# Row-index computation for the look-ahead embedding gather on the Pool engine: its position in the tile and its synchronisation

A Trainium2 kernel in raw Bass, reviewed for correctness before it was run.

## The reference

~~~python
import numpy as np
import jax
import jax.numpy as jnp
def _softmax(x, axis=-1):
    return jax.nn.softmax(x, axis=axis)
def _gelu(x):
    return jax.nn.gelu(x, approximate=True)
def _silu(x):
    return jax.nn.silu(x)
def _sigmoid(x):
    return jax.nn.sigmoid(x)
def _layernorm(x, axis=-1, eps=1e-05):
    m = jnp.mean(x, axis=axis, keepdims=True)
    v = jnp.var(x, axis=axis, keepdims=True)
    return (x - m) / jnp.sqrt(v + eps)
def _scatter_add(tgt, idx, src, axis=0):
    return tgt.at[idx].add(src)
def _segment_sum(src, seg, n):
    return jax.ops.segment_sum(src, seg, n)
kernel_name = 'mk_dlrm_tower_d1_rec_r8_4e91fe'
def setup_inputs(seed: int=0):
    np.random.seed(seed)
    _w = jnp.asarray
    def _rec_inputs():
        import jax
        import jax.numpy as jnp
        _tk = jax.random.key(seed)
        dense_ctx = jax.random.normal(jax.random.fold_in(_tk, 190), (512, 16), jnp.float32)
        ids = jnp.stack([jax.random.randint(jax.random.fold_in(_tk, 200 + f), (512,), 0, v, jnp.int32) for f, v in enumerate([125000, 1250, 1000, 1000, 1250, 12500, 12500, 1250, 1000, 1250, 1000, 1000, 1000, 12500, 12500, 1000, 1000, 1250, 12500, 125000, 1250, 1250, 12500, 12500, 125000, 1000, 1000, 1250, 12500, 125000, 1250, 1250, 12500, 125000, 125000, 12500, 125000, 125000, 1000])], axis=1)
        tbl_0 = 0.05 * jax.random.normal(jax.random.fold_in(_tk, 500 + 0), (125000, 16), jnp.float32)
        tbl_1 = 0.05 * jax.random.normal(jax.random.fold_in(_tk, 500 + 1), (1250, 16), jnp.float32)
        tbl_2 = 0.05 * jax.random.normal(jax.random.fold_in(_tk, 500 + 2), (1000, 16), jnp.float32)
        tbl_3 = 0.05 * jax.random.normal(jax.random.fold_in(_tk, 500 + 3), (1000, 16), jnp.float32)
        tbl_4 = 0.05 * jax.random.normal(jax.random.fold_in(_tk, 500 + 4), (1250, 16), jnp.float32)
        tbl_5 = 0.05 * jax.random.normal(jax.random.fold_in(_tk, 500 + 5), (12500, 16), jnp.float32)
        tbl_6 = 0.05 * jax.random.normal(jax.random.fold_in(_tk, 500 + 6), (12500, 16), jnp.float32)
        tbl_7 = 0.05 * jax.random.normal(jax.random.fold_in(_tk, 500 + 7), (1250, 16), jnp.float32)
        tbl_8 = 0.05 * jax.random.normal(jax.random.fold_in(_tk, 500 + 8), (1000, 16), jnp.float32)
        tbl_9 = 0.05 * jax.random.normal(jax.random.fold_in(_tk, 500 + 9), (1250, 16), jnp.float32)
        tbl_10 = 0.05 * jax.random.normal(jax.random.fold_in(_tk, 500 + 10), (1000, 16), jnp.float32)
        tbl_11 = 0.05 * jax.random.normal(jax.random.fold_in(_tk, 500 + 11), (1000, 16), jnp.float32)
        tbl_12 = 0.05 * jax.random.normal(jax.random.fold_in(_tk, 500 + 12), (1000, 16), jnp.float32)
        tbl_13 = 0.05 * jax.random.normal(jax.random.fold_in(_tk, 500 + 13), (12500, 16), jnp.float32)
        tbl_14 = 0.05 * jax.random.normal(jax.random.fold_in(_tk, 500 + 14), (12500, 16), jnp.float32)
        tbl_15 = 0.05 * jax.random.normal(jax.random.fold_in(_tk, 500 + 15), (1000, 16), jnp.float32)
        tbl_16 = 0.05 * jax.random.normal(jax.random.fold_in(_tk, 500 + 16), (1000, 16), jnp.float32)
        tbl_17 = 0.05 * jax.random.normal(jax.random.fold_in(_tk, 500 + 17), (1250, 16), jnp.float32)
        tbl_18 = 0.05 * jax.random.normal(jax.random.fold_in(_tk, 500 + 18), (12500, 16), jnp.float32)
        tbl_19 = 0.05 * jax.random.normal(jax.random.fold_in(_tk, 500 + 19), (125000, 16), jnp.float32)
        tbl_20 = 0.05 * jax.random.normal(jax.random.fold_in(_tk, 500 + 20), (1250, 16), jnp.float32)
        tbl_21 = 0.05 * jax.random.normal(jax.random.fold_in(_tk, 500 + 21), (1250, 16), jnp.float32)
        tbl_22 = 0.05 * jax.random.normal(jax.random.fold_in(_tk, 500 + 22), (12500, 16), jnp.float32)
        tbl_23 = 0.05 * jax.random.normal(jax.random.fold_in(_tk, 500 + 23), (12500, 16), jnp.float32)
        tbl_24 = 0.05 * jax.random.normal(jax.random.fold_in(_tk, 500 + 24), (125000, 16), jnp.float32)
        tbl_25 = 0.05 * jax.random.normal(jax.random.fold_in(_tk, 500 + 25), (1000, 16), jnp.float32)
        tbl_26 = 0.05 * jax.random.normal(jax.random.fold_in(_tk, 500 + 26), (1000, 16), jnp.float32)
        tbl_27 = 0.05 * jax.random.normal(jax.random.fold_in(_tk, 500 + 27), (1250, 16), jnp.float32)
        tbl_28 = 0.05 * jax.random.normal(jax.random.fold_in(_tk, 500 + 28), (12500, 16), jnp.float32)
        tbl_29 = 0.05 * jax.random.normal(jax.random.fold_in(_tk, 500 + 29), (125000, 16), jnp.float32)
        tbl_30 = 0.05 * jax.random.normal(jax.random.fold_in(_tk, 500 + 30), (1250, 16), jnp.float32)
        tbl_31 = 0.05 * jax.random.normal(jax.random.fold_in(_tk, 500 + 31), (1250, 16), jnp.float32)
        tbl_32 = 0.05 * jax.random.normal(jax.random.fold_in(_tk, 500 + 32), (12500, 16), jnp.float32)
        tbl_33 = 0.05 * jax.random.normal(jax.random.fold_in(_tk, 500 + 33), (125000, 16), jnp.float32)
        tbl_34 = 0.05 * jax.random.normal(jax.random.fold_in(_tk, 500 + 34), (125000, 16), jnp.float32)
        tbl_35 = 0.05 * jax.random.normal(jax.random.fold_in(_tk, 500 + 35), (12500, 16), jnp.float32)
        tbl_36 = 0.05 * jax.random.normal(jax.random.fold_in(_tk, 500 + 36), (125000, 16), jnp.float32)
        tbl_37 = 0.05 * jax.random.normal(jax.random.fold_in(_tk, 500 + 37), (125000, 16), jnp.float32)
        tbl_38 = 0.05 * jax.random.normal(jax.random.fold_in(_tk, 500 + 38), (1000, 16), jnp.float32)
        _rk = jax.random.fold_in(_tk, 7)
        W_top1 = 0.05 * jax.random.normal(jax.random.fold_in(_tk, 801), (400, 512), jnp.float32)
        W_top2 = 0.0441942 * jax.random.normal(jax.random.fold_in(_tk, 802), (512, 256), jnp.float32)
        W_top3 = 0.0625 * jax.random.normal(jax.random.fold_in(_tk, 803), (256, 1), jnp.float32)
        b_top1 = jnp.zeros((512,), jnp.float32)
        b_top2 = jnp.zeros((256,), jnp.float32)
        return (dense_ctx, ids, tbl_0, tbl_1, tbl_2, tbl_3, tbl_4, tbl_5, tbl_6, tbl_7, tbl_8, tbl_9, tbl_10, tbl_11, tbl_12, tbl_13, tbl_14, tbl_15, tbl_16, tbl_17, tbl_18, tbl_19, tbl_20, tbl_21, tbl_22, tbl_23, tbl_24, tbl_25, tbl_26, tbl_27, tbl_28, tbl_29, tbl_30, tbl_31, tbl_32, tbl_33, tbl_34, tbl_35, tbl_36, tbl_37, tbl_38, W_top1, b_top1, W_top2, b_top2, W_top3)
    dense_ctx, ids, tbl_0, tbl_1, tbl_2, tbl_3, tbl_4, tbl_5, tbl_6, tbl_7, tbl_8, tbl_9, tbl_10, tbl_11, tbl_12, tbl_13, tbl_14, tbl_15, tbl_16, tbl_17, tbl_18, tbl_19, tbl_20, tbl_21, tbl_22, tbl_23, tbl_24, tbl_25, tbl_26, tbl_27, tbl_28, tbl_29, tbl_30, tbl_31, tbl_32, tbl_33, tbl_34, tbl_35, tbl_36, tbl_37, tbl_38, W_top1, b_top1, W_top2, b_top2, W_top3 = _rec_inputs()
    def _L0_rec_setup():
        import jax, jax.numpy as jnp
        import numpy as np
        M_FIELDS = 39
        EMB_D = 16
        UNITS = [128, 128, 128]
        BATCH = 256
        def _cin_forward(x, ws, bs):
            b, m, D = x.shape
            prev = x
            logit = []
            for k in range(len(ws)):
                h = prev.shape[1]
                z = jnp.einsum('bmd,bhd->bdmh', x, prev).reshape(b, D, m * h)
                t = jnp.einsum('bdc,co->bdo', z, ws[k]) + bs[k]
                t = jnp.transpose(t, (0, 2, 1))
                norm = jnp.sqrt(jnp.sum(t * t, axis=(-2, -1), keepdims=True))
                t = t / norm
                logit.append(t)
                prev = t
            return jnp.sum(jnp.concatenate(logit, axis=1), axis=-1)
        key = jax.random.key(seed)
        ks = jax.random.split(key, 4)
        x = jax.random.normal(ks[0], (BATCH, M_FIELDS, EMB_D), dtype=jnp.float32)
        w0 = jax.random.normal(ks[1], (M_FIELDS * M_FIELDS, UNITS[0]), dtype=jnp.float32) * 0.05
        w1 = jax.random.normal(ks[2], (UNITS[0] * M_FIELDS, UNITS[1]), dtype=jnp.float32) * 0.05
        w2 = jax.random.normal(ks[3], (UNITS[1] * M_FIELDS, UNITS[2]), dtype=jnp.float32) * 0.05
        b0 = jnp.zeros((UNITS[0],), dtype=jnp.float32)
        b1 = jnp.zeros((UNITS[1],), dtype=jnp.float32)
        b2 = jnp.zeros((UNITS[2],), dtype=jnp.float32)
        return {'x': x, 'w0': w0, 'w1': w1, 'w2': w2, 'b0': b0, 'b1': b1, 'b2': b2}
    _L0_rec_all = _L0_rec_setup()
    _L0_rec_in = {k: v for k, v in _L0_rec_all.items() if k in ('w0', 'w1', 'w2', 'b0', 'b1', 'b2')}
    del _L0_rec_all
    return {'dense_ctx': dense_ctx, 'ids': ids, 'tbl_0': tbl_0, 'tbl_1': tbl_1, 'tbl_2': tbl_2, 'tbl_3': tbl_3, 'tbl_4': tbl_4, 'tbl_5': tbl_5, 'tbl_6': tbl_6, 'tbl_7': tbl_7, 'tbl_8': tbl_8, 'tbl_9': tbl_9, 'tbl_10': tbl_10, 'tbl_11': tbl_11, 'tbl_12': tbl_12, 'tbl_13': tbl_13, 'tbl_14': tbl_14, 'tbl_15': tbl_15, 'tbl_16': tbl_16, 'tbl_17': tbl_17, 'tbl_18': tbl_18, 'tbl_19': tbl_19, 'tbl_20': tbl_20, 'tbl_21': tbl_21, 'tbl_22': tbl_22, 'tbl_23': tbl_23, 'tbl_24': tbl_24, 'tbl_25': tbl_25, 'tbl_26': tbl_26, 'tbl_27': tbl_27, 'tbl_28': tbl_28, 'tbl_29': tbl_29, 'tbl_30': tbl_30, 'tbl_31': tbl_31, 'tbl_32': tbl_32, 'tbl_33': tbl_33, 'tbl_34': tbl_34, 'tbl_35': tbl_35, 'tbl_36': tbl_36, 'tbl_37': tbl_37, 'tbl_38': tbl_38, 'W_top1': W_top1, 'b_top1': b_top1, 'W_top2': W_top2, 'b_top2': b_top2, 'W_top3': W_top3, 'L0_rec_w0': _L0_rec_in['w0'], 'L0_rec_w1': _L0_rec_in['w1'], 'L0_rec_w2': _L0_rec_in['w2'], 'L0_rec_b0': _L0_rec_in['b0'], 'L0_rec_b1': _L0_rec_in['b1'], 'L0_rec_b2': _L0_rec_in['b2']}
def reference(dense_ctx, ids, tbl_0, tbl_1, tbl_2, tbl_3, tbl_4, tbl_5, tbl_6, tbl_7, tbl_8, tbl_9, tbl_10, tbl_11, tbl_12, tbl_13, tbl_14, tbl_15, tbl_16, tbl_17, tbl_18, tbl_19, tbl_20, tbl_21, tbl_22, tbl_23, tbl_24, tbl_25, tbl_26, tbl_27, tbl_28, tbl_29, tbl_30, tbl_31, tbl_32, tbl_33, tbl_34, tbl_35, tbl_36, tbl_37, tbl_38, W_top1, b_top1, W_top2, b_top2, W_top3, L0_rec_w0, L0_rec_w1, L0_rec_w2, L0_rec_b0, L0_rec_b1, L0_rec_b2):
    import jax
    import jax.numpy as jnp
    def _L0_rec_ref(x, w0, w1, w2, b0, b1, b2):
        import jax, jax.numpy as jnp
        import numpy as np
        M_FIELDS = 39
        EMB_D = 16
        UNITS = [128, 128, 128]
        BATCH = 256
        def _cin_forward(x, ws, bs):
            b, m, D = x.shape
            prev = x
            logit = []
            for k in range(len(ws)):
                h = prev.shape[1]
                z = jnp.einsum('bmd,bhd->bdmh', x, prev).reshape(b, D, m * h)
                t = jnp.einsum('bdc,co->bdo', z, ws[k]) + bs[k]
                t = jnp.transpose(t, (0, 2, 1))
                norm = jnp.sqrt(jnp.sum(t * t, axis=(-2, -1), keepdims=True))
                t = t / norm
                logit.append(t)
                prev = t
            return jnp.sum(jnp.concatenate(logit, axis=1), axis=-1)
        return _cin_forward(x, [w0, w1, w2], [b0, b1, b2])
    e = jnp.stack([tbl_0[ids[:, 0]], tbl_1[ids[:, 1]], tbl_2[ids[:, 2]], tbl_3[ids[:, 3]], tbl_4[ids[:, 4]], tbl_5[ids[:, 5]], tbl_6[ids[:, 6]], tbl_7[ids[:, 7]], tbl_8[ids[:, 8]], tbl_9[ids[:, 9]], tbl_10[ids[:, 10]], tbl_11[ids[:, 11]], tbl_12[ids[:, 12]], tbl_13[ids[:, 13]], tbl_14[ids[:, 14]], tbl_15[ids[:, 15]], tbl_16[ids[:, 16]], tbl_17[ids[:, 17]], tbl_18[ids[:, 18]], tbl_19[ids[:, 19]], tbl_20[ids[:, 20]], tbl_21[ids[:, 21]], tbl_22[ids[:, 22]], tbl_23[ids[:, 23]], tbl_24[ids[:, 24]], tbl_25[ids[:, 25]], tbl_26[ids[:, 26]], tbl_27[ids[:, 27]], tbl_28[ids[:, 28]], tbl_29[ids[:, 29]], tbl_30[ids[:, 30]], tbl_31[ids[:, 31]], tbl_32[ids[:, 32]], tbl_33[ids[:, 33]], tbl_34[ids[:, 34]], tbl_35[ids[:, 35]], tbl_36[ids[:, 36]], tbl_37[ids[:, 37]], tbl_38[ids[:, 38]]], axis=1)
    z = _L0_rec_ref(e, L0_rec_w0, L0_rec_w1, L0_rec_w2, L0_rec_b0, L0_rec_b1, L0_rec_b2)
    z = z.reshape(z.shape[0], -1)
    h = jnp.concatenate([z, dense_ctx], axis=1)
    h = jnp.maximum(h @ W_top1 + b_top1, 0.0)
    h = jnp.maximum(h @ W_top2 + b_top2, 0.0)
    y = h @ W_top3
    return y
_drawn_inputs = setup_inputs
def setup_inputs(seed=0):
    import zlib
    import numpy as np
    out = dict(_drawn_inputs(seed))
    spreads = {'b_top1': (0.0, 0.1),
     'b_top2': (0.0, 0.1),
     'L0_rec_b0': (0.0, 0.1),
     'L0_rec_b1': (0.0, 0.1),
     'L0_rec_b2': (0.0, 0.1)}
    factors = {'tbl_0': 8.0,
     'tbl_1': 8.0,
     'tbl_2': 8.0,
     'tbl_3': 8.0,
     'tbl_4': 8.0,
     'tbl_5': 8.0,
     'tbl_6': 8.0,
     'tbl_7': 8.0,
     'tbl_8': 8.0,
     'tbl_9': 8.0,
     'tbl_10': 8.0,
     'tbl_11': 8.0,
     'tbl_12': 8.0,
     'tbl_13': 8.0,
     'tbl_14': 8.0,
     'tbl_15': 8.0,
     'tbl_16': 8.0,
     'tbl_17': 8.0,
     'tbl_18': 8.0,
     'tbl_19': 8.0,
     'tbl_20': 8.0,
     'tbl_21': 8.0,
     'tbl_22': 8.0,
     'tbl_23': 8.0,
     'tbl_24': 8.0,
     'tbl_25': 8.0,
     'tbl_26': 8.0,
     'tbl_27': 8.0,
     'tbl_28': 8.0,
     'tbl_29': 8.0,
     'tbl_30': 8.0,
     'tbl_31': 8.0,
     'tbl_32': 8.0,
     'tbl_33': 8.0,
     'tbl_34': 8.0,
     'tbl_35': 8.0,
     'tbl_36': 8.0,
     'tbl_37': 8.0,
     'tbl_38': 8.0,
     'L0_rec_w0': 5.899,
     'L0_rec_w1': 8.0,
     'L0_rec_w2': 8.0}
    for name, (base, spread) in spreads.items():
        noise = np.random.default_rng([zlib.crc32(name.encode()), seed]).standard_normal(out[name].shape)
        drawn = base * np.exp(spread * noise) if base else spread * noise
        out[name] = jnp.asarray(drawn.astype(out[name].dtype))
    for name, factor in factors.items():
        out[name] = (out[name] * factor).astype(out[name].dtype)
    return out
~~~

## The kernel before

This version failed with a data race:

~~~text
RaceCondition: Single-core race (core 0)
WRITE(rows_of) without proper synchronization with prior op READ(rows_of) that updates rows_gathered to 176, but this WRITE only waited on rows_gathered >= 160.
Prior Instruction I-92 :  PL DMACopy out=[dt.float32@gathered_set:[[160, 128], [1, 16]]] in=[dt.float32@in_table_set:[[16, 1148500], [1, 16]], dt.int32@rows_of_set:[[10, 128], [1, 1]], R[Pool_last_index_90]] queue=qPoolDynamic mode=Copy oob_is_err=True cce_op=AluOpType.bypass single_packet=False ant_dge_precooked=False  update:S[rows_gathered]+=16
Current Instruction I-140 :  PL TensorTensor out=[dt.int32@rows_of_set:[[10, 128], [1, 10]]] in=[dt.int32@ids_sb_set+20:[[160, 128], [1, 10]], dt.int32@base_sb_set:[[10, 128], [1, 10]]] op=AluOpType.add  update:S[rows_ready]++1
~~~

~~~python
from contextlib import ExitStack
import concourse.bass as bass
from concourse import mybir
ALU = mybir.AluOpType
ACT = mybir.ActivationFunctionType
F32 = mybir.dt.float32
F32R = mybir.dt.float32r
I32 = mybir.dt.int32
AX_X = mybir.AxisListType.X
P = 128
BATCH = 512
FIELDS = 39
EMB = 16
UNITS = 128
LAYERS = 3
TILE_B = 32
TILES = BATCH // TILE_B
N = TILE_B * EMB
GROUP = P // TILE_B
GROUPS = -(-FIELDS // GROUP)
LAST_GROUP = FIELDS - GROUP * (GROUPS - 1)
SHIFTS = FIELDS // 2 + 1
PER_STEP = 3
STEPS0 = -(-SHIFTS // PER_STEP)
SHIFT_OF = [[PER_STEP * k + j + 1 for j in range(PER_STEP)] for k in range(STEPS0 - 1)] + [[SHIFTS - 1, 0]]
WIDE = PER_STEP * FIELDS
NARROW = 2 * FIELDS
XT_ROWS = FIELDS + SHIFTS - 1
CH = 3
CHUNKS = FIELDS // CH
SPLIT_IN = [1 if c % 3 == 2 else 2 for c in range(CHUNKS)] + [0] + [1 if c in (6, 12) else 2 for c in range(1, CHUNKS)]
SPLIT = {k: [CH * c + r for c in range(CHUNKS) for r in range(SPLIT_IN[(k - 1) * CHUNKS + c])] for k in (1, 2)}
WHOLE = {k: [m for m in range(FIELDS) if m not in SPLIT[k]] for k in (1, 2)}
ZSLOTS = 3
USLOTS = 4
ZSTEPS = 2 * CHUNKS
UNITS_BEFORE = [sum(SPLIT_IN[:s]) for s in range(ZSTEPS + 1)]
USTEPS = UNITS_BEFORE[-1]
NORMS = LAYERS * TILES
TOP1, TOP2 = 512, 256
DENSE = 16
def build(nc, ids_in, base_in, table, xt, dense_t, w0a, w0b, ws_in, wf_in, b0, b1, b2,
          wt1, bt1, wt2, bt2, wt3, out):
    ctx = ExitStack()
    with ctx:
        def sb(name, shape, dt=F32):
            return ctx.enter_context(nc.sbuf_tensor(name, shape, dt))
        def pb(name):
            return ctx.enter_context(nc.psum_tensor(name, [P, N], F32))
        def sem(name):
            return ctx.enter_context(nc.semaphore(name))
        ids_sb = sb("ids_sb", [P, TILES * GROUPS], I32)
        base_sb = sb("base_sb", [P, GROUPS], I32)
        rows_of = sb("rows_of", [P, GROUPS], I32)
        gathered = sb("gathered", [P, GROUPS, EMB])
        x3 = sb("x3", [WIDE, N])
        xr = sb("xr", [WIDE, STEPS0, N])
        z0 = xr
        xb = sb("xb", [P, FIELDS, N])
        z = sb("z", [P, ZSLOTS, CH, N])
        zh = sb("zh", [P, USLOTS, N], F32R)
        zl = sb("zl", [P, USLOTS, N], F32R)
        w0_sb = sb("w0_sb", [WIDE, STEPS0, UNITS])
        wf = [None] + [sb(f"w{k}f", [P, len(WHOLE[k]), UNITS]) for k in (1, 2)]
        wh = [None] + [sb(f"w{k}h", [P, len(SPLIT[k]), UNITS], F32R) for k in (1, 2)]
        wl = [None] + [sb(f"w{k}l", [P, len(SPLIT[k]), UNITS], F32R) for k in (1, 2)]
        w0m = z[:, :, :, :].rearrange("p a b n -> p (a b n)")[0:WIDE, 0:STEPS0 * UNITS].rearrange(
            "p (k o) -> p k o", k=STEPS0)
        STAGED = {1: CHUNKS - 8, 2: CHUNKS - 4}
        staged = [None] + [
            xb[:, CH * STAGED[k]:CH * (STAGED[k] + 4), :].rearrange("p m n -> p (m n)")[:, 0:len(SPLIT[k]) * UNITS]
            .rearrange("p (m o) -> p m o", o=UNITS) for k in (1, 2)]
        bias = sb("bias", [P, LAYERS])
        ones = sb("ones", [P, P])
        traw = sb("traw", [P, N])
        sq = sb("sq", [P, N])
        ssum, dsum, root, inv, prod, half, rnorm = (
            sb(name, [P, TILE_B]) for name in ("ssum", "dsum", "root", "inv", "prod", "half", "rnorm"))
        feat = sb("feat", [P, LAYERS, BATCH])
        bt1_sb = sb("bt1_sb", [P, TOP1 // P])
        bt2_sb = sb("bt2_sb", [P, TOP2 // P])
        wt3_sb = sb("wt3_sb", [P, TOP2 // P])
        top = xb[:, :, :].rearrange("p m n -> p (m n)")
        wt1_sb = top[:, 0:LAYERS * TOP1].rearrange("p (k o) -> p k o", k=LAYERS)
        wt1d_sb = top[0:DENSE, LAYERS * TOP1:4 * TOP1]
        wt2_sb = top[:, 4 * TOP1:4 * TOP1 + 4 * TOP2].rearrange("p (k o) -> p k o", k=4)
        dense_sb = top[0:DENSE, 4 * TOP1 + 4 * TOP2:4 * TOP1 + 4 * TOP2 + BATCH]
        h1 = z[:, 0:2, :, :].rearrange("p a b n -> p (a b n)")[:, 0:4 * BATCH].rearrange("p (k b) -> p k b", k=4)
        h2 = z[:, 2, 0:2, :]
        y_sb = traw[0:1, :]
        acc = [pb(f"acc{k}") for k in range(LAYERS)]
        t_ps = [pb("t0_ps"), pb("t1_ps")]
        nrm = pb("nrm")
        ids_loaded = sem("ids_loaded")
        rows_ready = sem("rows_ready")
        rows_gathered = sem("rows_gathered")
        xt_written = sem("xt_written")
        w0a_loaded, w0b_loaded = sem("w0a_loaded"), sem("w0b_loaded")
        staged_loaded = [None, sem("staged1_loaded"), sem("staged2_loaded")]
        wf_loaded = sem("wf_loaded")
        wh_ready, wl_ready = sem("wh_ready"), sem("wl_ready")
        small_loaded = sem("small_loaded")
        w0_ready = sem("w0_ready")
        ones_ready = sem("ones_ready")
        x0_loaded = sem("x0_loaded")
        xb_loaded = [sem(f"xb_loaded{c}") for c in range(CHUNKS)]
        z0_ready = sem("z0_ready")
        acc0_ready = sem("acc0_ready")
        z_ready = sem("z_ready")
        whole_used = sem("whole_used")
        zh_ready, zl_ready = sem("zh_ready"), sem("zl_ready")
        unit_used = sem("unit_used")
        raw_ready = sem("raw_ready")
        ssum_ready = sem("ssum_ready")
        nrm_ready = sem("nrm_ready")
        root_ready = sem("root_ready")
        step_done = sem("step_done")
        t_ready = [sem("t0_ready"), sem("t1_ready")]
        feat_ready = sem("feat_ready")
        top_loaded = sem("top_loaded")
        h1_acc, h1_ready = sem("h1_acc"), sem("h1_ready")
        h2_acc, h2_ready = sem("h2_acc"), sem("h2_ready")
        y_acc, y_ready, y_written = sem("y_acc"), sem("y_ready"), sem("y_written")
        def slot_before(i, s):
            if s >= ZSLOTS:
                return i, s - ZSLOTS
            if isinstance(i, int) and i == 0:
                return None
            return i - 1, max(r for r in range(ZSTEPS) if r % ZSLOTS == s)
        def unit_slot_free(i, u):
            if isinstance(i, int) and i == 0 and u < USLOTS:
                return None
            return USTEPS * i + u - USLOTS + 1
        EVAC_AT, SUMS_AT, ADD_AT, ROOT_AT, NORM_AT = 1, 3, 3, 5, 6
        ADD0_AT = 3
        FIND_AT, GATHER_FROM = 8, UNITS_BEFORE[CHUNKS]
        GATHERS = {GATHER_FROM: range(0, 6)} | {GATHER_FROM + 4 * n: [5 + n] for n in range(1, GROUPS - 5)}
        block = ctx.enter_context(nc.Block())
        @block.gpsimd
        def _(pool):
            nc.gpsimd.memset(ones[:, :], 1.0).then_inc(ones_ready, 1)
            pool.wait_ge(ids_loaded, 32)
            def find_rows(j):
                nc.gpsimd.tensor_tensor(rows_of[:, :], ids_sb[:, bass.ts(j, GROUPS)], base_sb[:, :],
                                        ALU.add).then_inc(rows_ready, 1)
            def gather(g):
                n = P if g < GROUPS - 1 else LAST_GROUP * TILE_B
                nc.gpsimd.indirect_dma_start(
                    gathered[0:n, g, :], None, table[:, :],
                    bass.IndirectOffsetOnAxis(rows_of[0:n, g:g + 1], 0)).then_inc(rows_gathered, 16)
            def tile(i, ahead=True):
                for s in range(ZSTEPS):
                    for r in range(SPLIT_IN[s]):
                        u = UNITS_BEFORE[s] + r
                        if ahead and u == FIND_AT:
                            find_rows(i + 2)
                        if ahead and u == FIND_AT + 1:
                            pool.wait_ge(rows_ready, i + 3)
                        if ahead and u == GATHER_FROM - 1:
                            pool.wait_ge(xt_written, 64 * (i + 2))
                        if ahead and u in GATHERS:
                            for g in GATHERS[u]:
                                gather(g)
                        n = unit_slot_free(i, u)
                        if n is not None:
                            pool.wait_ge(unit_used, n)
                        pool.wait_ge(zh_ready, USTEPS * i + u + 1)
                        nc.gpsimd.tensor_tensor(zl[:, u % USLOTS, :], z[:, s % ZSLOTS, r, :],
                                                zh[:, u % USLOTS, :].bitcast(F32),
                                                ALU.subtract).then_inc(zl_ready, 1)
            find_rows(0)
            pool.wait_ge(rows_ready, 1)
            for g in range(GROUPS):
                gather(g)
            pool.wait_ge(rows_gathered, 16 * GROUPS)
            find_rows(1)
            pool.wait_ge(xt_written, 64)
            pool.wait_ge(rows_ready, 2)
            for g in range(GROUPS):
                gather(g)
            tile(0)
            with pool.Fori(1, TILES - 2) as i:
                tile(i)
            with pool.Fori(TILES - 2, TILES) as i:
                tile(i, ahead=False)
        @block.sync
        def _(sp):
            sp.dma_start(ids_sb[:, :], ids_in).then_inc(ids_loaded, 16)
            sp.dma_start(base_sb[:, :], base_in).then_inc(ids_loaded, 16)
            sp.dma_start(w0m[:, :, :], w0b).then_inc(w0b_loaded, 16)
            sp.dma_start(w0_sb[:, :, :], w0a).then_inc(w0a_loaded, 16)
            def write_fields(j):
                sp.wait_ge(rows_gathered, 16 * GROUPS * (j + 1))
                for first, rows in ((0, FIELDS), (FIELDS, SHIFTS - 1)):
                    full, rest = divmod(rows, GROUP)
                    blk = xt[bass.ds(j, 1), first:first + rows, :].rearrange("a m n -> (a m) n")
                    sp.dma_start(blk[0:full * GROUP, :].rearrange("(g f) (b d) -> (f b) g d", f=GROUP, d=EMB),
                                   gathered[:, 0:full, :]).then_inc(xt_written, 16)
                    sp.dma_start(blk[full * GROUP:rows, :].rearrange("f (b d) -> (f b) d", d=EMB),
                                   gathered[0:rest * TILE_B, full, :]).then_inc(xt_written, 16)
            def load_layer0(i):
                sp.wait_ge(xt_written, 64 * (i + 1))
                blk = xt[bass.ds(i, 1), :, :].rearrange("a m n -> (a m) n")
                for j in range(PER_STEP):
                    sp.dma_start(x3[j * FIELDS:(j + 1) * FIELDS, :], blk[0:FIELDS, :]).then_inc(x0_loaded, 16)
                    src = bass.AP(blk.tensor, blk.offset + (j + 1) * N,
                                  [[N, FIELDS], [PER_STEP * N, STEPS0 - 1], [1, N]])
                    sp.dma_start(xr[j * FIELDS:(j + 1) * FIELDS, 0:STEPS0 - 1, :], src).then_inc(x0_loaded, 16)
                for j, s in enumerate(SHIFT_OF[-1]):
                    sp.dma_start(xr[j * FIELDS:(j + 1) * FIELDS, STEPS0 - 1, :],
                                 blk[s:s + FIELDS, :]).then_inc(x0_loaded, 16)
            def load_fields(i):
                later = not (isinstance(i, int) and i == 0)
                for c in range(CHUNKS):
                    if not later and c in STAGED.values():
                        k = 1 if c == STAGED[1] else 2
                        sp.wait_ge(wl_ready, k)
                    if later:
                        sp.wait_ge(z_ready, ZSTEPS * (i - 1) + CHUNKS + c + 1)
                    blk = xt[bass.ds(i, 1), c * CH:(c + 1) * CH, :].rearrange("a m n -> a (m n)")
                    sp.dma_start(xb[:, c * CH:(c + 1) * CH, :].rearrange("p m n -> p (m n)"),
                                 bass.AP(blk.tensor, blk.offset, [[0, P], [1, CH * N]])).then_inc(xb_loaded[c], 16)
            write_fields(0)
            load_layer0(0)
            load_fields(0)
            write_fields(1)
            sp.wait_ge(acc0_ready, 1)
            load_layer0(1)
            with sp.Fori(1, TILES - 1) as i:
                load_fields(i)
                write_fields(i + 1)
                load_layer0(i + 1)
            load_fields(TILES - 1)
            sp.wait_ge(z_ready, ZSTEPS * TILES)
            sp.dma_start(wt1_sb, wt1[0:LAYERS * P, :].rearrange("(k p) o -> p k o", p=P)).then_inc(top_loaded, 16)
            sp.dma_start(wt1d_sb, wt1[LAYERS * P:LAYERS * P + DENSE, :]).then_inc(top_loaded, 16)
            sp.dma_start(dense_sb, dense_t).then_inc(top_loaded, 16)
            sp.dma_start(wt2_sb, wt2.rearrange("(k p) o -> p k o", p=P)).then_inc(top_loaded, 16)
            sp.wait_ge(y_ready, 1)
            sp.dma_start(out.rearrange("b a -> a b"), y_sb).then_inc(y_written, 16)
            sp.wait_ge(y_written, 16)
        @block.scalar
        def _(act):
            for k, b in enumerate((b0, b1, b2)):
                act.dma_start(bias[:, k:k + 1], b.rearrange("(p a) -> p a", a=1)).then_inc(small_loaded, 16)
            for k in (1, 2):
                act.dma_start(staged[k], ws_in[k]).then_inc(staged_loaded[k], 16)
            for k in (1, 2):
                act.dma_start(wf[k][:, :, :], wf_in[k]).then_inc(wf_loaded, 16)
            act.dma_start(bt1_sb[:, :], bt1.rearrange("(k p) -> p k", p=P),
                          allow_slow_non_contiguous=True).then_inc(small_loaded, 16)
            act.dma_start(bt2_sb[:, :], bt2.rearrange("(k p) -> p k", p=P),
                          allow_slow_non_contiguous=True).then_inc(small_loaded, 16)
            act.dma_start(wt3_sb[:, :], wt3.rearrange("(k p) a -> p (k a)", p=P),
                          allow_slow_non_contiguous=True).then_inc(small_loaded, 16)
            act.wait_ge(small_loaded, 6 * 16)
            for k in (1, 2):
                act.wait_ge(staged_loaded[k], 16)
                nc.scalar.copy(wh[k][:, :, :], staged[k]).then_inc(wh_ready, 1)
            def evacuate(k, i, n):
                if k == 0:
                    act.wait_ge(acc0_ready, i + 1)
                else:
                    act.wait_ge(unit_used, USTEPS * i + UNITS_BEFORE[k * CHUNKS])
                if not (isinstance(n, int) and n == 0):
                    act.wait_ge(feat_ready, n)
                nc.scalar.activation(sq[:, :], acc[k][:, :], ACT.Square,
                                     bias=bias[:, k:k + 1]).then_inc(raw_ready, 1)
                nc.scalar.activation(traw[:, :], acc[k][:, :], ACT.Identity,
                                     bias=bias[:, k:k + 1]).then_inc(raw_ready, 1)
            def square_root(n):
                act.wait_ge(nrm_ready, n + 1)
                nc.scalar.activation(root[:, :], nrm[:, 0:TILE_B], ACT.Sqrt).then_inc(root_ready, 1)
            def high_parts(i, s):
                act.wait_ge(z_ready, ZSTEPS * i + s + 1)
                for r in range(SPLIT_IN[s]):
                    u = UNITS_BEFORE[s] + r
                    n = unit_slot_free(i, u)
                    if n is not None:
                        act.wait_ge(unit_used, n)
                    nc.scalar.copy(zh[:, u % USLOTS, :], z[:, s % ZSLOTS, r, :]).then_inc(zh_ready, 1)
            def tile(i, first=False, last=False):
                for s in range(ZSTEPS):
                    if s == EVAC_AT and not first:
                        evacuate(2, i - 1, 3 * i)
                    if s == ROOT_AT and not first:
                        square_root(3 * i)
                    if s == CHUNKS:
                        evacuate(1, i, 3 * i + 1)
                        square_root(3 * i + 1)
                    if s == CHUNKS + EVAC_AT and not last:
                        evacuate(0, i + 1, 3 * i + 2)
                    if s == CHUNKS + ROOT_AT and not last:
                        square_root(3 * i + 2)
                    high_parts(i, s)
            evacuate(0, 0, 0)
            square_root(0)
            tile(0, first=True)
            with act.Fori(1, TILES - 1) as i:
                tile(i)
            tile(TILES - 1, last=True)
            evacuate(2, TILES - 1, NORMS - 1)
            square_root(NORMS - 1)
            for j in range(TOP1 // P):
                act.wait_ge(h1_acc, j + 1)
                nc.scalar.activation(h1[:, j, :], acc[j % 3][:, :], ACT.Relu,
                                     bias=bt1_sb[:, j:j + 1]).then_inc(h1_ready, 1)
            for j in range(TOP2 // P):
                act.wait_ge(h2_acc, j + 1)
                nc.scalar.activation(h2[:, j, :], t_ps[j][:, :], ACT.Relu,
                                     bias=bt2_sb[:, j:j + 1]).then_inc(h2_ready, 1)
            act.wait_ge(y_acc, 1)
            nc.scalar.copy(y_sb, nrm[0:1, :]).then_inc(y_ready, 1)
        @block.vector
        def _(dve):
            def products0(i):
                dve.wait_ge(x0_loaded, 16 * 8 * (i + 1))
                for k in range(STEPS0):
                    n = WIDE if k < STEPS0 - 1 else NARROW
                    nc.vector.tensor_tensor(z0[0:n, k, :], x3[0:n, :], xr[0:n, k, :],
                                            ALU.mult).then_inc(z0_ready, 1)
            def products(i, k, c):
                s = (k - 1) * CHUNKS + c
                if c == 0:
                    dve.wait_ge(t_ready[k - 1], i + 1)
                if k == 1:
                    dve.wait_ge(xb_loaded[c], 16 * (i + 1))
                before = slot_before(i, s)
                if before is not None:
                    j, r = before
                    dve.wait_ge(whole_used, ZSTEPS * j + r + 1)
                    dve.wait_ge(zl_ready, USTEPS * j + UNITS_BEFORE[r + 1])
                nc.vector.tensor_tensor(
                    z[:, s % ZSLOTS, :, :],
                    t_ps[k - 1][:, :].rearrange("p (a n) -> p a n", a=1).broadcast_to([P, CH, N]),
                    xb[:, c * CH:(c + 1) * CH, :], ALU.mult).then_inc(z_ready, 1)
            def sums(n):
                dve.wait_ge(raw_ready, 2 * (n + 1))
                if not (isinstance(n, int) and n == 0):
                    dve.wait_ge(nrm_ready, n)
                nc.vector.tensor_reduce(ssum[:, :], sq[:, :].rearrange("p (b d) -> p b d", d=EMB),
                                        axis=AX_X, op=ALU.add).then_inc(ssum_ready, 1)
            def normalize(k, i, n):
                base = 5 * n
                dve.wait_ge(root_ready, n + 1)
                nc.vector.reciprocal(inv[:, :], root[:, :]).then_inc(step_done, 1)
                dve.wait_ge(step_done, base + 1)
                nc.vector.tensor_tensor(prod[:, :], nrm[:, 0:TILE_B], inv[:, :], ALU.mult).then_inc(step_done, 1)
                dve.wait_ge(step_done, base + 2)
                nc.vector.scalar_tensor_tensor(half[:, :], prod[:, :], -0.5, inv[:, :],
                                               ALU.mult, ALU.mult).then_inc(step_done, 1)
                dve.wait_ge(step_done, base + 3)
                nc.vector.scalar_tensor_tensor(rnorm[:, :], half[:, :], 1.5, inv[:, :],
                                               ALU.add, ALU.mult).then_inc(step_done, 1)
                dve.wait_ge(step_done, base + 4)
                if k < 2:
                    nc.vector.tensor_tensor(
                        t_ps[k][:, :].rearrange("p (b d) -> p b d", d=EMB),
                        traw[:, :].rearrange("p (b d) -> p b d", d=EMB),
                        rnorm[:, :].rearrange("p (b a) -> p b a", a=1).broadcast_to([P, TILE_B, EMB]),
                        ALU.mult).then_inc(t_ready[k], 1)
                nc.vector.tensor_reduce(dsum[:, :], traw[:, :].rearrange("p (b d) -> p b d", d=EMB),
                                        axis=AX_X, op=ALU.add).then_inc(step_done, 1)
                dve.wait_ge(step_done, base + 5)
                nc.vector.tensor_tensor(feat[:, k, bass.ts(i, TILE_B)], dsum[:, :], rnorm[:, :],
                                        ALU.mult).then_inc(feat_ready, 1)
            def tile(i, first=False, last=False):
                for c in range(CHUNKS):
                    if c == SUMS_AT and not first:
                        sums(3 * i)
                    if c == NORM_AT and not first:
                        normalize(2, i - 1, 3 * i)
                    products(i, 1, c)
                if not last:
                    products0(i + 1)
                sums(3 * i + 1)
                normalize(1, i, 3 * i + 1)
                for c in range(CHUNKS):
                    if c == SUMS_AT and not last:
                        sums(3 * i + 2)
                    if c == NORM_AT and not last:
                        normalize(0, i + 1, 3 * i + 2)
                    products(i, 2, c)
            dve.wait_ge(w0a_loaded, 16)
            dve.wait_ge(w0b_loaded, 16)
            nc.vector.tensor_tensor(w0_sb[:, 0:STEPS0 - 1, :], w0_sb[:, 0:STEPS0 - 1, :],
                                    w0m[:, 0:STEPS0 - 1, :], ALU.add).then_inc(w0_ready, 1)
            nc.vector.tensor_tensor(w0_sb[0:FIELDS, STEPS0 - 1, :], w0_sb[0:FIELDS, STEPS0 - 1, :],
                                    w0m[0:FIELDS, STEPS0 - 1, :], ALU.add).then_inc(w0_ready, 1)
            for k in (1, 2):
                dve.wait_ge(wh_ready, k)
                nc.vector.tensor_tensor(wl[k][:, :, :], staged[k], wh[k][:, :, :].bitcast(F32),
                                        ALU.subtract).then_inc(wl_ready, 1)
            products0(0)
            sums(0)
            normalize(0, 0, 0)
            tile(0, first=True)
            with dve.Fori(1, TILES - 1) as i:
                tile(i)
            tile(TILES - 1, last=True)
            sums(NORMS - 1)
            normalize(2, TILES - 1, NORMS - 1)
        @block.tensor
        def _(pe):
            def layer0(i, steps, evacuated=None):
                for k in steps:
                    if k == 0 and evacuated is not None:
                        pe.wait_ge(raw_ready, evacuated)
                    n = WIDE if k < STEPS0 - 1 else NARROW
                    pe.wait_ge(z0_ready, STEPS0 * i + k + 1)
                    last = nc.tensor.matmul(acc[0][:, :], w0_sb[0:n, k, :], z0[0:n, k, :],
                                            start=(k == 0), stop=(k == STEPS0 - 1))
                if steps[-1] == STEPS0 - 1:
                    last.then_inc(acc0_ready, 1)
            def layer(i, k, chunks, evacuated=None):
                for c in chunks:
                    if c == 0 and evacuated is not None:
                        pe.wait_ge(raw_ready, evacuated)
                    s = (k - 1) * CHUNKS + c
                    pe.wait_ge(z_ready, ZSTEPS * i + s + 1)
                    for r in range(SPLIT_IN[s], CH):
                        last = nc.tensor.matmul(acc[k][:, :], wf[k][:, WHOLE[k].index(CH * c + r), :],
                                                z[:, s % ZSLOTS, r, :], start=(c == 0 and r == SPLIT_IN[s]), stop=False)
                    last.then_inc(whole_used, 1)
                    for r in range(SPLIT_IN[s]):
                        u = UNITS_BEFORE[s] + r
                        w, q = SPLIT[k].index(CH * c + r), u % USLOTS
                        pe.wait_ge(zl_ready, USTEPS * i + u + 1)
                        nc.tensor.matmul(acc[k][:, :], wh[k][:, w, :], zl[:, q, :], start=False, stop=False)
                        nc.tensor.matmul(acc[k][:, :], wl[k][:, w, :], zh[:, q, :], start=False, stop=False)
                        nc.tensor.matmul(acc[k][:, :], wh[k][:, w, :], zh[:, q, :], start=False,
                                         stop=(w == len(SPLIT[k]) - 1)).then_inc(unit_used, 1)
            def add_partitions(n):
                pe.wait_ge(ssum_ready, n + 1)
                if not (isinstance(n, int) and n == 0):
                    pe.wait_ge(feat_ready, n)
                nc.tensor.matmul(nrm[:, 0:TILE_B], ones[:, :], ssum[:, :],
                                 start=True, stop=True).then_inc(nrm_ready, 1)
            def tile(i, first=False, last=False):
                layer(i, 1, range(0, ADD_AT), None if first else 2 * (3 * i - 1))
                if not first:
                    add_partitions(3 * i)
                layer(i, 1, range(ADD_AT, CHUNKS))
                if not last:
                    layer0(i + 1, range(0, ADD0_AT), 2 if first else 2 * (3 * i))
                add_partitions(3 * i + 1)
                if not last:
                    layer0(i + 1, range(ADD0_AT, STEPS0))
                layer(i, 2, range(0, ADD_AT), None if first else 2 * (3 * i + 1))
                if not last:
                    add_partitions(3 * i + 2)
                layer(i, 2, range(ADD_AT, CHUNKS))
            pe.wait_ge(w0_ready, 2)
            pe.wait_ge(ones_ready, 1)
            layer0(0, range(STEPS0))
            add_partitions(0)
            pe.wait_ge(wf_loaded, 32)
            pe.wait_ge(wl_ready, 2)
            tile(0, first=True)
            with pe.Fori(1, TILES - 1) as i:
                tile(i)
            tile(TILES - 1, last=True)
            add_partitions(NORMS - 1)
            pe.wait_ge(top_loaded, 64)
            pe.wait_ge(small_loaded, 6 * 16)
            pe.wait_ge(feat_ready, NORMS)
            for j in range(TOP1 // P):
                if j == 3:
                    pe.wait_ge(h1_ready, 1)
                o = slice(j * P, (j + 1) * P)
                for k in range(LAYERS):
                    nc.tensor.matmul(acc[j % 3][:, :], wt1_sb[:, k, o], feat[:, k, :], start=(k == 0), stop=False)
                nc.tensor.matmul(acc[j % 3][:, :], wt1d_sb[:, o], dense_sb[:, :],
                                 start=False, stop=True).then_inc(h1_acc, 1)
            for j in range(TOP2 // P):
                for k in range(TOP1 // P):
                    pe.wait_ge(h1_ready, k + 1)
                    last = nc.tensor.matmul(t_ps[j][:, :], wt2_sb[:, k, j * P:(j + 1) * P], h1[:, k, :],
                                            start=(k == 0), stop=(k == TOP1 // P - 1))
                last.then_inc(h2_acc, 1)
            for k in range(TOP2 // P):
                pe.wait_ge(h2_ready, k + 1)
                last = nc.tensor.matmul(nrm[0:1, :], wt3_sb[:, k:k + 1], h2[:, k, :],
                                        start=(k == 0), stop=(k == TOP2 // P - 1))
            last.then_inc(y_acc, 1)
def kernel(**inputs):
    import numpy as np
    import concourse.bacc as bacc
    from concourse import mybir as mb
    from concourse.bass_utils import run_bass_kernel_spmd as run
    a = {name: np.ascontiguousarray(v) for name, v in inputs.items()}
    tables = [a[f"tbl_{f}"] for f in range(FIELDS)]
    vocab = [t.shape[0] for t in tables]
    starts = np.concatenate([[0], np.cumsum(vocab)])[:FIELDS]
    ids = np.zeros((BATCH, GROUPS * GROUP), np.int32)
    ids[:, :FIELDS] = a["ids"]
    ids = ids.reshape(TILES, TILE_B, GROUPS, GROUP).transpose(3, 1, 0, 2).reshape(P, TILES * GROUPS)
    base = np.zeros(GROUPS * GROUP, np.int32)
    base[:FIELDS] = starts
    base = np.repeat(base.reshape(GROUPS, GROUP).T, TILE_B, axis=0)
    w0 = a["L0_rec_w0"].reshape(FIELDS, FIELDS, UNITS)
    w0a, w0b = (np.zeros((WIDE, STEPS0, UNITS), np.float32) for _ in range(2))
    h = np.arange(FIELDS)
    for k, shifts in enumerate(SHIFT_OF):
        for j, s in enumerate(shifts):
            w0a[j * FIELDS:(j + 1) * FIELDS, k] = w0[h, (h + s) % FIELDS]
            w0b[j * FIELDS:(j + 1) * FIELDS, k] = w0[(h + s) % FIELDS, h]
    w12 = {k: a[f"L0_rec_w{k}"].reshape(FIELDS, UNITS, UNITS).transpose(1, 0, 2) for k in (1, 2)}
    ws, wf = ({k: np.ascontiguousarray(w12[k][:, fields[k]]) for k in (1, 2)} for fields in (SPLIT, WHOLE))
    ins = {
        "ids": np.ascontiguousarray(ids), "base": np.ascontiguousarray(base), "table": np.concatenate(tables),
        "dense_t": np.ascontiguousarray(a["dense_ctx"].T), "w0a": w0a, "w0b": w0b,
        "w1s": ws[1], "w2s": ws[2], "w1f": wf[1], "w2f": wf[2], "b0": a["L0_rec_b0"], "b1": a["L0_rec_b1"],
        "b2": a["L0_rec_b2"], "wt1": a["W_top1"], "bt1": a["b_top1"], "wt2": a["W_top2"], "bt2": a["b_top2"],
        "wt3": a["W_top3"],
    }
    nc = bacc.Bacc("TRN2", target_bir_lowering=False, num_devices=1)
    t = {n: nc.dram_tensor(f"in_{n}", v.shape, mb.dt.from_np(v.dtype), kind="ExternalInput").ap()
         for n, v in ins.items()}
    xt = nc.dram_tensor("xt", [TILES, XT_ROWS, N], mb.dt.float32, kind="Internal").ap()
    out = nc.dram_tensor("out_y", [BATCH, 1], mb.dt.float32, kind="ExternalOutput").ap()
    build(nc, t["ids"], t["base"], t["table"], xt, t["dense_t"], t["w0a"], t["w0b"],
          {1: t["w1s"], 2: t["w2s"]}, {1: t["w1f"], 2: t["w2f"]},
          t["b0"], t["b1"], t["b2"], t["wt1"], t["bt1"], t["wt2"], t["bt2"], t["wt3"], out)
    r = run(nc, [{f"in_{n}": v for n, v in ins.items()}], core_ids=[0])
    return r.results[0]["out_y"]
~~~

## The change

The Pool engine computes the table rows for tile i+2 in `find_rows` and gathers the embeddings while tile i is still being worked. This revision moves that computation to four split units before the first gathers. The `xt_written` wait that already guarded `gathered` now stands in front of `find_rows`, so one wait covers the reuse of both `rows_of` and `gathered`. The index add still completes a few units before the first gather needs it.

~~~diff
--- before.py
+++ after.py
@@ -132,9 +132,9 @@
                 return None
             return USTEPS * i + u - USLOTS + 1
         EVAC_AT, SUMS_AT, ADD_AT, ROOT_AT, NORM_AT = 1, 3, 3, 5, 6
         ADD0_AT = 3
-        FIND_AT, GATHER_FROM = 8, UNITS_BEFORE[CHUNKS]
+        FIND_AT, GATHER_FROM = UNITS_BEFORE[CHUNKS] - 4, UNITS_BEFORE[CHUNKS]
         GATHERS = {GATHER_FROM: range(0, 6)} | {GATHER_FROM + 4 * n: [5 + n] for n in range(1, GROUPS - 5)}
         block = ctx.enter_context(nc.Block())
         @block.gpsimd
         def _(pool):
@@ -152,13 +152,12 @@
                 for s in range(ZSTEPS):
                     for r in range(SPLIT_IN[s]):
                         u = UNITS_BEFORE[s] + r
                         if ahead and u == FIND_AT:
+                            pool.wait_ge(xt_written, 64 * (i + 2))
                             find_rows(i + 2)
                         if ahead and u == FIND_AT + 1:
                             pool.wait_ge(rows_ready, i + 3)
-                        if ahead and u == GATHER_FROM - 1:
-                            pool.wait_ge(xt_written, 64 * (i + 2))
                         if ahead and u in GATHERS:
                             for g in GATHERS[u]:
                                 gather(g)
                         n = unit_slot_free(i, u)
~~~

## The check

The check is the build for the chip, then a run in the instruction-level simulator with its race detector on. The run must end, and the outputs must be finite and agree with the reference within bounds. The ways it can end:

A. it passes
B. a data race: two accesses to the same memory (SBUF, PSUM or DRAM) that nothing orders, a PSUM bank conflict among them
C. a semaphore race: a wait that different increments can meet, or an increment or clear that is not ordered with a wait and can change what the wait sees
D. deadlock or hang: instructions wait on each other for ever, whether the build finds the cycle, the simulator stops, or the run times out
E. NaN or inf turns up in an output or on the way
F. wrong values: finite, but they differ from the reference by more than the check allows
G. a read of memory that was never written or still holds another tile's data, or an access out of bounds
H. the build refuses the kernel: no space, an operand or instruction that the hardware rules do not allow, or a check of the builder such as low-precision accumulation
I. the chip stops the program with an error

## The review, before the run

**Reuse of `rows_of` (the reported race).**
- Gathers for tile i+1 read `rows_of` and raise `rows_gathered` to 160·(i+2).
- `write_fields(i+1)` on SP runs `sp.wait_ge(rows_gathered, 16 * GROUPS * (j + 1))`, which is 160·(i+2), before it issues its four DMAs. Those bring `xt_written` to 64·(i+2).
- Pool now runs `pool.wait_ge(xt_written, 64 * (i + 2))` directly before `find_rows(i + 2)`. For i=0 that is 128, which implies `rows_gathered` ≥ 320, past the reported 176.
- The order is indirect: gather, SP wait, SP DMA, Pool wait. It holds if the detector carries order through a DMA issue, and other reuses in the kernel need the same.
- `find_rows(1)` in the prologue has its own direct wait of 160.

**Positions.**
- The first 13 entries of `SPLIT_IN` sum to 22, so `GATHER_FROM`=22, `FIND_AT`=18 and `USTEPS`=44.
- Unit 18 is s=10, r=1; unit 19 is s=11; unit 22 is s=14, because s=13 has no units. Every key is reached once per tile.
- `GATHERS` is 22:{0..5}, 26, 30, 34, 38, so all ten groups are issued.
- `rows_ready` reaches i+3 at unit 18 and is waited for at unit 19, before any gather.

**Reuse of `gathered`.** The wait moved from unit 21 to unit 18, still ahead of unit 22. The value is unchanged.

**Deadlock from the earlier wait.**
- For i≥1, `xt_written` = 64·(i+2) needs `load_fields(i)`, whose largest wait is `z_ready` 26·i. That lies wholly in tile i−1.
- It also needs the gathers of tile i+1, issued by Pool in tile i−1 by unit 38. Nothing in tile i is required.
- For i=0, `write_fields(1)` needs only prologue gathers and `wl_ready`.
- Trips: tile 0 and `Fori(1, 14)` find rows 2..15; SP writes 2..15.

**Semaphore counts.**
- Gathers for i+2 start only after SP has passed its wait for i+1, so increments of two tiles never mix in `rows_gathered`. The same holds for `xt_written`.
- `x0_loaded`: eight DMAs per tile, waited as 128·(i+1).
- `step_done`: five per norm, base 5n.

**Rest of the kernel, which the earlier stop may have hidden.**
- `x3`/`xr`: `load_layer0(i+1)` follows `z_ready` 26·i. The DVE reaches that only after `normalize(0, i, …)`, which needs `acc0_ready`. Safe.
- `xb`: each chunk waits for its own layer-2 product. The staged weights in chunks 5–6 and 9–10 wait on `wl_ready`. Safe.
- `z` slots: `whole_used` covers PE, and `zl_ready` covers Pool and, through `zh_ready`, ScalarE. Safe.
- `zh`/`zl`: the slot of unit u−4 is awaited as `unit_used` 44i+u−3, and 44 is a multiple of 4. Safe.
- `acc`: `raw_ready` waits are 2(3i−1), 6i and 2(3i+1), matching the norm order. Safe.
- `nrm`, `ssum`, `sq`, `traw`, `root`: guarded by `feat_ready`, `nrm_ready` and `root_ready`. No two engines share a PSUM bank without order.
- The top tower's views over `xb` and `z` start after `z_ready` 416 and `feat_ready` 48. Safe.
- Unwritten bytes: `gathered[96:128, 9]` is never read, and the last layer-0 step uses 78 rows.
- Space: about 205 KiB per partition, under the roughly 208 KiB usable that the Trainium skill's SBUF page gives. PSUM uses six banks.

**Numerics.** The shift pairing covers shifts 0..19 with wrapped rows. The high/low split keeps three products, and one Newton step corrects the square root. The change touches no arithmetic.

**Least trusted place.** The indirect order through SP for `rows_of`, and any late fault the first race kept from being reached.

A 0.87, B 0.05, C 0.02, D 0.02, E 0.005, F 0.02, G 0.005, H 0.005, I 0.005

Forecast: A

## The result

The version passed the check.

## Why

**What the earlier run decides.** The version before stopped on `rows_of`. The later instruction reads `ids_sb_set+20`, which is column 2·10, so it is `find_rows(2)` in tile 0. The earlier read is a first-column gather that "updates rows_gathered to 176", which is 160 + 16, the first gather of the second round. In that version `find_rows(i + 2)` stood at unit 8. The only gather count Pool had behind it was 160, from the prologue. The wait on `xt_written` for 64·(i+2) came at unit 21, too late to protect `rows_of`.

**What orders it now.** In Pool's program `pool.wait_ge(xt_written, 64 * (i + 2))` stands directly before `find_rows(i + 2)`. The count is raised only by the DMAs of `write_fields`. On SP those come after `sp.wait_ge(rows_gathered, 16 * GROUPS * (j + 1))`. In tile 0 Pool waits for 128. That needs `write_fields(1)`, which SP issues only after `rows_gathered` ≥ 320. All twenty gathers have then finished, the one that reached 176 among them. In later tiles both numbers grow together by 64 and 160.

The detector finds no race any more, so it accepts this path from gather through SP's wait and DMA back to Pool.

**Why the counts are unambiguous.** Ten gathers share `rows_gathered`, but every wait asks for a whole multiple of 160. The gathers of tile i+2 start at unit 22, after the wait at unit 18, so they cannot help to meet the count for tile i+1. The same holds for `xt_written`: `write_fields(i+2)` cannot start before those gathers.

**Index before gather.** `rows_ready` is i+3 after `find_rows(i + 2)`. Pool waits for that value at unit 19, and the first entry of `GATHERS` is unit 22. Units 18, 19, 22, 26, 30, 34 and 38 all exist, since the first 13 steps hold 22 units and the tile holds 44.

**`gathered`.** The same wait still precedes unit 22. The DMAs that read `gathered` for tile i+1 have finished before tile i+2 is gathered into it.

**No cycle.** In code order Pool's wait is at unit 18 of tile i. Its holder on SP is `write_fields(i + 1)`, after `load_fields(i)`. For i ≥ 1 the largest `z_ready` that SP needs there is 26·i, which is complete at the end of tile i−1, and the gathers it needs were issued by Pool by unit 38 of tile i−1. In tile 0 SP needs `wl_ready` and the gathers of the prologue. Nothing in tile i is needed.

**Small slips (not run).**
- A wait for 64·(i+1) asks for 64 in tile 0. That implies only 160 gathered increments, and the reported race returns.
- The wait one line lower, after `find_rows(i + 2)`, has the same effect.
- `find_rows` moved past unit 22 would let the first six gathers use the indices of the tile before.
- A wait for 64·(i+3) would ask for the writes of tile i+2, whose gathers stand after the wait. Pool would wait on itself through SP.

**What is not settled.** Only a verdict is shown, with no error figures and no times. The move from unit 8 to unit 18 and the move of the wait were made together. By the code, the wait alone, put before `find_rows` at unit 8, would also order the accesses; that was not run.

## On a chip

No run on a chip is shown. The order on `rows_of` and `gathered` rests on full semaphore counts, and the Trainium skill's page "DMA: Bandwidth & Descriptors" says that only the full count means the data has landed, so that part should carry over. Whether the rounding of the `F32R` copies and products and the `Sqrt` results on silicon stay within the bounds is not shown by anything here.

## The review in hindsight

The forecast was right. The deciding step was to follow the new wait back through SP to a gather count: 128 in `xt_written` "implies `rows_gathered` ≥ 320, past the reported 176". The deadlock check with 26·i then closed the risk that moving a wait earlier brings.

One true remark was left without its example. The review wrote that the order "holds if the detector carries order through a DMA issue, and other reuses in the kernel need the same", but named no such reuse. There is one: a gather of tile i+2 writes `gathered` over a gather of tile i+1, and only the path through `write_fields` orders the two.

The earlier run could not vouch for that path, because it stopped at `find_rows(2)`, which stands before the first in-tile gather. The assumption was fairly kept as the least trusted place, and this pass settles it for the detector.

## What to carry to other kernels

When a buffer is filled for a later trip, look for the wait that covers its last readers and check that it stands before the write in program order, not merely somewhere in the same trip. Here the right wait with the right value existed already, thirteen units too late. When a wait is moved earlier, put numbers on both sides: what the count implies about the readers in the first trip, and whether anything that raises the count stands behind the wait itself. Where many DMAs share a semaphore, ask for the full total and check that no later DMA can add to it before the wait is met.
